# A change to a kernel

A Trainium2 kernel in raw Bass. Each change is traced through the code before it is run; then its result is given, and at the end why.

## The kernel

This version passes the check below. Parts that the changes do not touch are left out, as marked.

~~~python
from collections import namedtuple
from contextlib import ExitStack
import numpy as np
import concourse.bass as bass
from concourse import mybir
# ... lines 6 to 11 stand in the diff
P = 128
TOK = 2048
NT = TOK // P
TB = TOK // 512
C = 64
NCH = TOK // C
M = C // 2 + 1
KL = 4
NH_ = M - KL
KS = 7
HEADS, KV, HD = 16, 4, 64
FF = 512
FB = FF // P
H1, D1 = 16, 8
G4 = 4
HG = H1 // G4
VW = 16
EXP = 8
# ... lines 30 to 36 left out
FFN = [("w1", 512), ("w2", 512), ("h1", 2048), ("h2", 2048), ("w3", 512), ("s1", 4), ("s2", 4), ("hs1", 4),
       ("hs2", 4), ("s3", 1)]
ATTN = [("kw1", 512), ("qw1", 512), ("vw1", H1 * VW), ("vb1", H1 * VW), ("kb1", HG), ("qb1", HG), ("fc", 128),
# ... lines 40 to 45 stand in the diff
ln_z zT_ready hT_ready hT_first hT_second w_first w_second w2_split e_first e_second af_ready ah_ready bh_ready bf_ready hb_free diag_ready bcast_ready bcast_copied dft_ready spec_copied dc_ready qkv_ready q_copied
kv_copied kv_zero gate_ready g_ready alpha_ready pad_zero conv_step gelu_ready pw_ready pw_step y_ready
mask_ready s_ready s_max s_sub s_exp s_sum s_rcp p_ready pT_ready pT_copied o_ready o_copied aT_ready low_step
# ... lines 49 to 56 stand in the diff
            return where.enter_context(nc.sbuf_tensor(name, shape, dt))
        sem = namedtuple("Semaphores", SEMS)(*[ctx.enter_context(nc.semaphore(n)) for n in SEMS])
        ps = ctx.enter_context(nc.psum_tensor("ps", [P, 8, 512], F32))
        x = sb("x", [P, NT, P])
        z = sb("z", [P, NT, P])
# ... lines 62 to 68 stand in the diff
        sd = sb("sd", [P, NT])
        rstd = sb("rstd", [P, NT])
        silu = sb("silu", [P, 2])
        modv = sb("modv", [P, 12])
# ... lines 73 to 76 left out
        cv = sb("cv", [P, 4])
# ... lines 78 to 83 left out
        gb = sb("gb", [P, 2, P])
        hs = sb("hs", [P, FB])
        ss = sb("ss", [P, FB])
        kb_lo = sb("kb_lo", [P, HG])
# ... lines 88 to 93 stand in the diff
            spectral = ExitStack()
            with spectral:
                DW = sb("DW", [P, width(MODS)], where=spectral)
# ... lines 97 to 142 left out
        l2 = ExitStack()
# ... lines 144 to 164 stand in the diff
                views[name] = tensor[:, at:at + n]
# ... lines 166 to 172 stand in the diff
        def bank(n):
            return ps[:, n, :]
        def tiles4(ap):
            return ap.rearrange("p (t d) -> p t d", t=4)
        def cols(i, size):
            return slice(i * size, (i + 1) * size) if isinstance(i, int) else bass.ts(i, size)
        def due(count):
            return not isinstance(count, int) or count > 0
# ... lines 181 to 196 left out
        turn_at = {t: i for i, t in enumerate(turns)}
# ... lines 198 to 203 stand in the diff
            at = turn_at[what]
            return 2 * (at % 2) if at <= last_nat else at % 2
# ... lines 206 to 208 left out
        def wait_turn(engine, *what):
            at = turn_at[what]
# ... lines 211 to 230 left out
        def _(sp):
            x_tiles = x_in.rearrange("(t p) d -> p t d", p=P)
            for b in range(TB):
                sp.dma_start(x[:, 4 * b:4 * b + 4, :], x_tiles[:, 4 * b:4 * b + 4, :]).then_inc(sem.x_in, 16)
# ... lines 235 to 255 stand in the diff
            pool.wait_ge(sem.x1_ready, TB)
# ... lines 257 to 261 left out
            def fill(qb, hg):
                if not (isinstance(qb, int) and qb == 0):
                    pool.wait_ge(sem.st_ready, 64 * (4 * (qb - 1) + hg + 1))
                pool.tensor_copy(Qb[:, hg, :], Qs[:, hg, cols(qb, 512)]).then_inc(sem.q_filled, 1)
            def split_max(grp):
                at = 3 * grp
# ... lines 268 to 271 left out
                pool.tensor_scalar(mhi[:, :], mn[:, :], -1.0, None, ALU.mult).then_inc(sem.m_step, 1)
                pool.tensor_scalar(m2[:, :, 0:4], mn4, -1.0, None, ALU.mult).then_inc(sem.m_step, 1)
                pool.wait_ge(sem.m_step, at + 2)
                pool.tensor_tensor(m2[:, :, 4:8], m2[:, :, 0:4], mhi[:, :].bitcast(F32).rearrange("p (q g) -> p q g", g=G4),
                                   ALU.subtract).then_inc(sem.m_step, 1)
            for hg in range(1, HG):
                pool.wait_ge(sem.kq_done, stacks.index((1, hg, 0)) + 1)
# ... lines 279 to 281 left out
            for grp in range(1, 16):
# ... lines 283 to 288 stand in the diff
            act.dma_start(SW[:, :], spectral_in).then_inc(sem.spectral_in, 16)
# ... lines 290 to 296 left out
            def ln_out(k):
                for b in range(TB):
                    act.wait_ge(sem.zT_ready, TB * (k - 1) + b + 1)
                    act.activation(hT[:, 512 * b:512 * b + 512], bank(1 + b), ACT.Identity,
                                   bias=modv[:, 3 * k:3 * k + 1], scale=cv[:, k:k + 1]).then_inc(sem.hT_ready, 1)
                    if k != 2:
                        first = (hT0 if k == 1 else hT1)[0]
                        act.activation(first[:, 512 * b:512 * b + 512], bank(1 + b), ACT.Identity,
                                       bias=modv[:, 3 * k:3 * k + 1], scale=cv[:, k:k + 1]) \
# ... lines 306 to 309 left out
            for u in range(8):
                act.wait_ge(sem.dft_ready, u + 1)
                sp_ = spectrum(u % 4)
                act.activation(xhi[:, :, 4 * u:4 * u + 4, KS - 1:], sp_[:, :, :, KL:M], ACT.Identity,
                               scale=cv[:, 0:1]).then_inc(sem.spec_copied, 1)
# ... lines 315 to 359 left out
            act.activation(w1_[0][:, 0, :], fw["w1"], ACT.Copy).then_inc(sem.w_first, 1)
            act.activation(w1_[0][:, 1, :], fw["w2"], ACT.Copy).then_inc(sem.w_first, 1)
# ... lines 362 to 434 left out
            act.activation(U[:, :], bank(6), ACT.Copy).then_inc(sem.u_copied, 1)
# ... lines 436 to 452 stand in the diff
                act.activation(yT[:, b % 2, :], bank(2 + b % 2), ACT.Identity, bias=fcbg[:, 0:1],
# ... lines 454 to 483 stand in the diff
            pe.wait_ge(sem.silu_ready, 1)
# ... lines 485 to 490 left out
            for u in range(8):
                pe.wait_ge(sem.ln_z, 1 + 2 * (u + 1))
# ... lines 493 to 574 left out
            for n in range(2):
                pe.matmul(ps[:, 7, n * P:n * P + P], cw["ones"], diag[:, n, :], start=True, stop=True) \
                  .then_inc(sem.bcast_ready, 1)
            def z_transposes(k):
# ... lines 579 to 585 stand in the diff
            pe.wait_ge(sem.ffn_in, 16)
            pe.wait_ge(sem.bcast_copied, 2)
            def three(to, w, v, start, stop):
                pe.matmul(to, w[0], v[0], start=start, stop=False)
                pe.matmul(to, w[0], v[1], start=False, stop=False)
                return pe.matmul(to, w[1], v[0], start=False, stop=stop)
            def both(parts, *where):
                return [p[where] for p in parts]
            every = slice(None)
# ... lines 595 to 602 left out
            def ffn_hidden(tb, half):
                src, w, ready = ((act_a, h1_, sem.a_ready), (act_b, h2_, sem.b_ready))[half]
                for ob in range(FB):
                    if due(8 * tb + 4 * half + ob - 1):
                        pe.wait_ge(sem.hb_free, 8 * tb + 4 * half + ob - 1)
                    for fb in range(FB):
                        if ob == 0:
                            pe.wait_ge(ready, 4 * tb + fb + 1)
                        col = fb * FF + ob * P
# ... lines 612 to 776 left out
            for b in range(TB):
# ... lines 778 to 782 left out
                if due(b - 1):
                    pe.wait_ge(sem.fc_copied, b - 1)
# ... lines 785 to 787 left out
                pe.wait_ge(sem.fc_copied, b + 1)
                if due(b - 1):
                    pe.wait_ge(sem.aux_ready, b - 1)
                for i in range(4):
                    last = pe.transpose(ps[:, 4 + b % 2, i * P:i * P + P], yT[:, b % 2, i * P:i * P + P], ident)
# ... lines 793 to 858 stand in the diff
                for t in range(4 * b, 4 * b + 4):
                    dve.bn_stats(st[:, t, :], x[:, t, :]).then_inc(sem.stats, 1)
                dve.wait_ge(sem.stats, 32 * k + 8 * b + 4)
                for t in range(4 * b, 4 * b + 4):
                    dve.bn_aggr(mv[:, t, :], st[:, t, :]).then_inc(sem.stats, 1)
            def ln(k):
                dve.wait_ge(sem.stats, 32 * k + 32)
                dve.tensor_scalar(ve[:, :], mv[:, :, 1], 1e-5, None, ALU.add).then_inc(sem.ln_var, 1)
                dve.wait_ge(sem.ln_std, k + 1)
# ... lines 868 to 874 stand in the diff
            dve.tensor_tensor(silu[:, :], silu[:, :], dw_["c"], ALU.mult).then_inc(sem.silu_ready, 1)
# ... lines 876 to 880 left out
            dve.tensor_copy(modv[:, :], ps[:, 7, 0:12]).then_inc(sem.vec, 1)
            dve.wait_ge(sem.vec, 1)
            dve.tensor_scalar(cv[:, :], mod_cols[:, :, 1], 1.0, None, ALU.add).then_inc(sem.vec, 1)
            dve.wait_ge(sem.vec, 2)
            dve.tensor_scalar(gsgn[:, :], gate_raw, 0.0, 2.0, ALU.is_ge, ALU.mult).then_inc(sem.vec, 1)
# ... lines 886 to 1003 left out
                dve.tensor_tensor(w1_[1][:, i, :], fw[("w1", "w2")[i]], w1_[0][:, i, :].bitcast(F32),
                                  ALU.subtract).then_inc(sem.w_second, 1)
# ... lines 1006 to 1121 left out
            dve.wait_ge(sem.e_first, 1)
            dve.tensor_tensor(rw1_[1][:, :], mw["rw1"], rw1_[0][:, :].bitcast(F32), ALU.subtract) \
               .then_inc(sem.e_second, 1)
            for b in range(TB):
                dve.wait_ge(sem.yn_ready, b + 1)
                xt = x[:, 4 * b:4 * b + 4, :]
# ... lines 1128 to 1194 stand in the diff
        a = np.asarray(parts[name], np.float32)
        full = np.zeros((P, n), np.float32)
# ... lines 1197 to 1199 left out
def _constants():
# ... lines 1201 to 1211 left out
    return {
        "dft": dft, "idft": idft, "ident": np.eye(P), "ones": np.ones((P, P)),
        "mask_row": (token == blocks), "mask_col": np.tile(np.where(token > blocks, -1e30, 0.0), (1, 4)),
        "before": np.tile(np.tril(np.ones((EXP, EXP)), -1).reshape(1, -1), (P, 1)),
# ... lines 1216 to 1224 left out
    for part in range(3):
# ... lines 1226 to 1261 left out
    moe = {
        "rw1": i["L1_ffn_rw1"], "rb1": _columns(i["L1_ffn_rb1"]), "rw2": _blocks(i["L1_ffn_rw2"]),
        "rb2": np.broadcast_to(i["L1_ffn_rb2"][None], (P, EXP)),
        "ew1": i["L1_ffn_W1"].transpose(1, 0, 2).reshape(P, -1), "eb1": _columns(i["L1_ffn_b1"].reshape(-1)),
        "ew2": _blocks(i["L1_ffn_W2"].reshape(EXP * FF, P)), "eb2": i["L1_ffn_b2"],
    }
# ... lines 1268 to 1279 left out
~~~

## The check

Each version is built for the chip and then run in the instruction-level simulator with its race detector on. The run must end, and the outputs must be finite and agree with the reference within bounds. A version can fail by a data race, a semaphore race, a deadlock, NaN or inf, wrong values, a read of memory that it has not written, or a refusal by the build. The simulator fills memory that was never written with NaN and refuses most reads of bytes that still belong to an earlier tile.

## Change 1, to the kernel above

~~~diff
--- before.py
+++ after.py
@@ -6,6 +6,7 @@
 F32 = mybir.dt.float32
 F32R = mybir.dt.float32r
 BF16 = mybir.dt.bfloat16
+I32 = mybir.dt.int32
 ALU = mybir.AluOpType
 ACT = mybir.ActivationFunctionType
 AX = mybir.AxisListType.X
@@ -40,6 +41,9 @@
         ("fcb", 1)]
 MOE = [("rw1", 512), ("rb1", 4), ("rw2", 32), ("rb2", 8), ("ew1", EXP * FF), ("eb1", EXP * FB),
        ("ew2", EXP * FF), ("eb2", 128)]
+ROUTER = [("rw1", 512), ("rb1", 4), ("rw2", 32), ("rb2", 8), ("eb2", 128)]
+TILES = TOK * 2 // 512 + EXP - 1
+ROW = 132
 def width(pack):
     return sum(n for _, n in pack)
 SEMS = """x_in consts_in mods_in spectral_in ffn_in attn_in moe_in silu_sig silu_ready mod_ready vec stats ln_var ln_std
@@ -49,8 +53,10 @@
 yT_ready yT_copied idft_ready x1_ready u_ready t_ready ug_ready a_ready h_ready b_ready w3_ready w3_scaled
 x2_ready kq_ready kq_hi kq_done v_ready v_copied q_filled busy_done bank_ready bank_read rows_read m_top m_step
 first_filled mrow_in st_ready exp_done pv_ready u_copied u_zero u_rcp oT_ready oT_copied fc_ready
-fc_copied yn_ready x3_ready rh_ready rh_copied sc_ready sc_copied scT_ready gt_step gtT_ready gtT_copied
-b2_ready acc_step eh_ready eh_copied ey_ready acc_ready out_ready out_done aux_ready""".split()
+fc_copied yn_ready aux_ready zero_set buf_zero index_made index_real lower_made row_pads row_ids row_twin eb2_scaled rh_ready rh_copied
+sc_ready sc_read pick_step picked gate_exp gate_step prod_made gated place_ready placed slot_ready sent count_ready tab_step
+gtT_ready gtT_copied b2_ready base_ready base_out w1_in w2_in b1_in rows_in w1_hi w1_lo gT_ready gh_ready hh_ready gl_ready
+eh_ready eh_copied ey_ready target_ready scaled added""".split()
 def adaln_pair(nc, x_in, consts_in, mods_in, spectral_in, ffn_in, attn_in, moe_in, out):
     with ExitStack() as ctx:
         def sb(name, shape, dt=F32, where=ctx):
@@ -62,7 +68,7 @@
         hT = sb("hT", [P, TOK])
         CW = sb("CW", [P, width(CONSTS)])
         AW = sb("AW", [P, width(ATTN)])
-        MW = sb("MW", [P, width(MOE)])
+        MW = sb("MW", [P, width(ROUTER)])
         st = sb("st", [P, NT, 6])
         mv = sb("mv", [P, NT, 2])
         ve = sb("ve", [P, NT])
@@ -88,6 +94,11 @@
         qb_lo = sb("qb_lo", [P, HG])
         kb_one = sb("kb_one", [P, HG])
         fcbg = sb("fcbg", [P, 1])
+        zeros = sb("zeros", [P, 12 * ROW])
+        index = sb("index", [P, 173], I32)
+        index_f = sb("index_f", [P, 173])
+        lower = sb("lower", [P, P])
+        buf = nc.dram_tensor("buf", (P * ROW, ROW), F32).ap()
         l0 = ExitStack()
         with l0:
             FW = sb("FW", [P, width(FFN)], where=l0)
@@ -144,21 +155,50 @@
         with l2:
             hT1 = [sb(f"hT1_{i}", [P, TOK], F32R, where=l2) for i in range(2)]
             rw1_ = [sb(f"rw1_{i}", [P, FF], F32R, where=l2) for i in range(2)]
-            ew1_ = [sb(f"ew1_{i}", [P, EXP * FF], F32R, where=l2) for i in range(2)]
             OnT = sb("OnT", [P, 2, 512], where=l2)
             yT = sb("yT", [P, 2, 512], where=l2)
-            rh = sb("rh", [P, FB, 512], where=l2)
-            eh = sb("eh", [P, 2, FB, 512], where=l2)
-            scT = sb("scT", [8, 512], where=l2)
-            sc = sb("sc", [P, 4, 8], where=l2)
-            cmp = sb("cmp", [P, 4, 8, 8], where=l2)
-            tie = sb("tie", [P, 4, 8, 8], where=l2)
-            rank = sb("rank", [P, 4, 8], where=l2)
+            zx = sb("zx", [P, NT, 2, ROW], where=l2)
+            rh = sb("rh", [P, 2, FB, 512], where=l2)
+            sc = sb("sc", [P, NT, EXP], where=l2)
+            cmp = sb("cmp", [P, 4, EXP, EXP], where=l2)
+            tie = sb("tie", [P, 4, EXP, EXP], where=l2)
+            rank = sb("rank", [P, 4, EXP], where=l2)
+            chosen = sb("chosen", [P, NT, 2, EXP], where=l2)
+            picks = sb("picks", [P, NT, EXP], where=l2)
+            run = sb("run", [P, TB + 1, EXP], where=l2)
+            part = sb("part", [P, EXP], where=l2)
             top = sb("top", [P, 4], where=l2)
             gs = sb("gs", [P, 4], where=l2)
-            gate = sb("gate", [P, 4, 8], where=l2)
-            gtT = sb("gtT", [8, 512], where=l2)
-            acc = sb("acc", [P, 4, P], where=l2)
+            gate = sb("gate", [P, NT, EXP], where=l2)
+            prod = sb("prod", [P, 4, 2, EXP], where=l2)
+            slot_f = sb("slot_f", [P, 4, 2], where=l2)
+            slot = sb("slot", [P, NT, 2], I32, where=l2)
+            tiles_of = sb("tiles_of", [P, EXP], where=l2)
+            over = sb("over", [P, EXP, 4], where=l2)
+            tri = sb("tri", [P, EXP, EXP], where=l2)
+            starts = sb("starts", [P, EXP], where=l2)
+            ends = sb("ends", [P, EXP], where=l2)
+            past = sb("past", [P, TILES, EXP], where=l2)
+            past_tiles = sb("past_tiles", [P, TILES, EXP], where=l2)
+            expert_f = sb("expert_f", [P, TILES], where=l2)
+            first_f = sb("first_f", [P, TILES], where=l2)
+            place_f = sb("place_f", [P, TILES], where=l2)
+            expert = sb("expert", [P, TILES], I32, where=l2)
+            place = sb("place", [P, TILES], I32, where=l2)
+            gtT = sb("gtT", [8, 2, 512], where=l2)
+            eb2g = sb("eb2g", [EXP, P], where=l2)
+            w1 = sb("w1", [P, 2, FF], where=l2)
+            w1h = sb("w1h", [P, 2, FF], F32R, where=l2)
+            w1l = sb("w1l", [P, 2, FF], F32R, where=l2)
+            w2 = sb("w2", [P, 2, FF], where=l2)
+            b1 = sb("b1", [P, 2, FB], where=l2)
+            gz = sb("gz", [P, 2, 4, ROW], where=l2)
+            target = sb("target", [P, 2, 4], I32, where=l2)
+            gh = sb("gh", [P, 2, 512], where=l2)
+            ghh = sb("ghh", [P, 2, 512], F32R, where=l2)
+            ghl = sb("ghl", [P, 2, 512], F32R, where=l2)
+            eh = sb("eh", [P, 2, FB, 512], where=l2)
+            ye = sb("ye", [P, 2, 4, P], where=l2)
         def columns(tensor, pack):
             at, views = 0, {}
             for name, n in pack:
@@ -166,7 +206,7 @@
                 at += n
             return views
         cw, dw_, sw, fw, aw, mw = (columns(t, p) for t, p in ((CW, CONSTS), (DW, MODS), (SW, SPECTRAL), (FW, FFN),
-                                                              (AW, ATTN), (MW, MOE)))
+                                                              (AW, ATTN), (MW, ROUTER)))
         ident = cw["ident"]
         def wide(ap, shape, axis):
             return ap.unsqueeze(axis).broadcast_to(shape)
@@ -198,6 +238,10 @@
         last_nat = max(turn_at[t] for t in turns if t[0] == "nat")
         def score(n):
             return bank((4, 5, 7)[n % 3])
+        token_at, choice_at, tile_at, limit_at, base_at = 0, 16, 18, 33, 37
+        lower_at = 45
+        w1_at = width(MOE[:4])
+        b1_at, w2_at, b2_at = width(MOE[:5]), width(MOE[:6]), width(MOE[:7])
         def up_bank(fb):
             return bank((0, 1, 4, 5)[fb])
         def turn_bank(*what):
@@ -235,21 +279,53 @@
             sp.dma_start(CW[:, :], consts_in).then_inc(sem.consts_in, 16)
             sp.dma_start(FW[:, :], ffn_in).then_inc(sem.ffn_in, 16)
             sp.dma_start(AW[:, :], attn_in).then_inc(sem.attn_in, 16)
-            sp.dma_start(MW[:, :], moe_in).then_inc(sem.moe_in, 16)
+            sp.dma_start(MW[:, 0:w1_at], moe_in[:, 0:w1_at]).then_inc(sem.moe_in, 16)
+            sp.dma_start(MW[:, w1_at:w1_at + P], moe_in[:, b2_at:b2_at + P]).then_inc(sem.moe_in, 16)
+            sp.wait_ge(sem.zero_set, 1)
+            buf_rows = buf.rearrange("(p r) d -> p (r d)", p=P)
             for grp in range(16):
                 sp.wait_ge(sem.rows_read, grp + 1)
                 for part in range(2):
                     sp.dma_start(Qb[24 + part:P:32, grp % 4, :].bitcast(F32), mT[4 * part:4 * part + 4, :].bitcast(F32)) \
                       .then_inc(sem.mrow_in, 16)
+                if 2 <= grp < 13:
+                    sp.dma_start(buf_rows[:, 12 * ROW * (grp - 2):12 * ROW * (grp - 1)], zeros[:, :]).then_inc(sem.buf_zero, 16)
             out_tiles = out.rearrange("(t p) d -> p t d", p=P)
             for b in range(TB):
-                sp.wait_ge(sem.x3_ready, b + 1)
-                sp.dma_start(out_tiles[:, 4 * b:4 * b + 4, :], x[:, 4 * b:4 * b + 4, :]).then_inc(sem.out_done, 16)
-            sp.wait_ge(sem.out_done, 16 * TB)
+                sp.wait_ge(sem.base_ready, b + 1)
+                sp.dma_start(out_tiles[:, 4 * b:4 * b + 4, :], x[:, 4 * b:4 * b + 4, :]).then_inc(sem.base_out, 16)
+            quads = buf.rearrange("(p q) d -> p q d", q=4)
+            sp.wait_ge(sem.tab_step, 13)
+            sp.wait_ge(sem.sent, 16 * 2 * NT)
+            for i in range(TILES):
+                e = sp.value_load(expert[0:1, i:i + 1], min_val=0, max_val=EXP - 1)
+                r = sp.value_load(place[0:1, i:i + 1], min_val=0, max_val=4 * EXP)
+                if i > 1:
+                    sp.wait_ge(sem.scaled, 4 * (i - 1))
+                sp.dma_start(gz[:, i % 2, :, :], quads[bass.ds(r * P, P), :, :]).then_inc(sem.rows_in, 16)
+                if i > 1:
+                    sp.wait_ge(sem.w1_lo, i - 1)
+                sp.dma_start(w1[:, i % 2, :], moe_in[:, bass.ds(e * FF + w1_at, FF)]).then_inc(sem.w1_in, 16)
+                if i > 1:
+                    sp.wait_ge(sem.eh_copied, 4 * (i - 1))
+                sp.dma_start(b1[:, i % 2, :], moe_in[:, bass.ds(e * FB + b1_at, FB)]).then_inc(sem.b1_in, 16)
+                if i > 1:
+                    sp.wait_ge(sem.ey_ready, i - 1)
+                sp.dma_start(w2[:, i % 2, :], moe_in[:, bass.ds(e * FF + w2_at, FF)]).then_inc(sem.w2_in, 16)
+            sp.wait_ge(sem.added, 64 * TILES)
         @block_.gpsimd
         def _(pool):
             pool.memset(xhi[:, :, :, 0:KS - 1], 0.0).then_inc(sem.pad_zero, 1)
             pool.memset(Kp[:, :, :, :], 0.0).then_inc(sem.kv_zero, 1)
+            pool.memset(zeros[:, :], 0.0).then_inc(sem.zero_set, 1)
+            pool.iota(index[:, token_at:token_at + NT], [[P, NT]], base=-TOK, channel_multiplier=1).then_inc(sem.index_made, 1)
+            pool.iota(index[:, choice_at:choice_at + 2], [[1, 2]], base=0, channel_multiplier=0).then_inc(sem.index_made, 1)
+            pool.iota(index[:, tile_at:tile_at + TILES], [[1, TILES]], base=0, channel_multiplier=0).then_inc(sem.index_made, 1)
+            pool.iota(index[:, limit_at:limit_at + 4], [[512, 4]], base=0, channel_multiplier=0).then_inc(sem.index_made, 1)
+            pool.iota(index[:, base_at:base_at + EXP], [[TOK, EXP]], base=0, channel_multiplier=0).then_inc(sem.index_made, 1)
+            pool.iota(index[:, lower_at:lower_at + P], [[1, P]], base=0, channel_multiplier=-1).then_inc(sem.index_made, 1)
+            pool.wait_ge(sem.index_made, 6)
+            pool.tensor_copy(index_f[:, :], index[:, :]).then_inc(sem.index_real, 1)
             pool.wait_ge(sem.mods_in, 16)
             pool.tensor_copy(mrow[:, :], dw_["mask_row"][0:32, :]).then_inc(sem.mask_ready, 1)
             pool.tensor_copy(mcol[:, :], dw_["mask_col"][0:32, :]).then_inc(sem.mask_ready, 1)
@@ -283,6 +359,43 @@
                 split_max(grp)
                 if grp <= 12:
                     fill((grp - 1) // 4 + 1, (grp - 1) % 4)
+            pool.wait_ge(sem.index_real, 1)
+            pool.wait_ge(sem.yn_ready, 1)
+            for c in range(2):
+                pool.tensor_copy(zx[:, :, c, P], index_f[:, token_at:token_at + NT]).then_inc(sem.row_ids, 1)
+                pool.memset(zx[:, :, c, P + 2:ROW], 0.0).then_inc(sem.row_pads, 1)
+            for b in range(TB):
+                pool.wait_ge(sem.ln_z, 17 * 3 + 1 + 4 * (b + 1))
+                pool.tensor_copy(zx[:, 4 * b:4 * b + 4, 1, 0:P], zx[:, 4 * b:4 * b + 4, 0, 0:P]).then_inc(sem.row_twin, 1)
+            pool.wait_ge(sem.row_ids, 2)
+            pool.wait_ge(sem.row_pads, 2)
+            pool.wait_ge(sem.row_twin, TB)
+            pool.wait_ge(sem.buf_zero, 16 * 11)
+            for b in range(TB):
+                pool.wait_ge(sem.slot_ready, b + 1)
+                pool.wait_ge(sem.gated, b + 1)
+                for t in range(4 * b, 4 * b + 4):
+                    for c in range(2):
+                        pool.indirect_dma_start(buf[:, :], bass.IndirectOffsetOnAxis(slot[:, t, c:c + 1], 0), zx[:, t, c, :], None,
+                                                bounds_check=EXP * TOK - 1, oob_is_err=False).then_inc(sem.sent, 16)
+            def first_weights(i):
+                pool.wait_ge(sem.w1_in, 16 * (i + 1))
+                if i > 1:
+                    pool.wait_ge(sem.eh_ready, 4 * (i - 1))
+                pool.tensor_copy(w1h[:, i % 2, :], w1[:, i % 2, :]).then_inc(sem.w1_hi, 1)
+            first_weights(0)
+            first_weights(1)
+            pool.wait_ge(sem.base_out, 16 * TB)
+            for i in range(TILES):
+                pool.wait_ge(sem.target_ready, i + 1)
+                pool.wait_ge(sem.scaled, 4 * (i + 1))
+                if i:
+                    pool.wait_ge(sem.added, 64 * i)
+                for q in range(4):
+                    pool.indirect_dma_start(out[:, :], bass.IndirectOffsetOnAxis(target[:, i % 2, q:q + 1], 0), ye[:, i % 2, q, :], None,
+                                            bounds_check=TOK - 1, oob_is_err=False, compute_op=ALU.add).then_inc(sem.added, 16)
+                if i + 2 < TILES:
+                    first_weights(i + 2)
         @block_.scalar
         def _(act):
             act.dma_start(DW[:, :], mods_in).then_inc(sem.mods_in, 16)
@@ -436,17 +549,12 @@
             def fc_in(b):
                 act.wait_ge(sem.oT_ready, b + 1)
                 act.activation(OnT[:, b % 2, :], bank(b % 2), ACT.Copy).then_inc(sem.oT_copied, 1)
-            act.wait_ge(sem.moe_in, 16)
+            act.wait_ge(sem.moe_in, 32)
             act.activation(rw1_[0][:, :], mw["rw1"], ACT.Copy).then_inc(sem.e_first, 1)
-            def split_experts(e):
-                act.activation(ew1_[0][:, e * FF:e * FF + FF], mw["ew1"][:, e * FF:e * FF + FF], ACT.Copy) \
-                   .then_inc(sem.e_first, 1)
             fc_in(0)
             for b in range(TB):
                 if b + 1 < TB:
                     fc_in(b + 1)
-                for e in range(2 * b, 2 * b + 2):
-                    split_experts(e)
                 act.wait_ge(sem.fc_ready, b + 1)
                 if due(b - 1):
                     act.wait_ge(sem.yn_ready, b - 1)
@@ -454,30 +562,48 @@
                                scale=gv[:, 2:3]).then_inc(sem.fc_copied, 1)
             ln_std(3)
             ln_out(3)
-            def moe(tb):
+            def router(tb):
+                if tb > 1:
+                    act.wait_ge(sem.sc_ready, tb - 1)
                 for fb in range(FB):
                     act.wait_ge(sem.rh_ready, 4 * tb + fb + 1)
-                    act.activation(rh[:, fb, :], up_bank(fb), ACT.Relu, bias=mw["rb1"][:, fb:fb + 1]) \
+                    act.activation(rh[:, tb % 2, fb, :], up_bank(fb), ACT.Relu, bias=mw["rb1"][:, fb:fb + 1]) \
                        .then_inc(sem.rh_copied, 1)
-                def hidden(e):
-                    for fb in range(FB):
-                        act.wait_ge(sem.eh_ready, 32 * tb + 4 * e + fb + 1)
-                        col = e * FB + fb
-                        act.activation(eh[:, e % 2, fb, :], up_bank(fb), ACT.Relu,
-                                       bias=mw["eb1"][:, col:col + 1]).then_inc(sem.eh_copied, 1)
-                act.wait_ge(sem.sc_ready, tb + 1)
-                act.activation(scT[:, :], ps[0:8, 6, :], ACT.Copy).then_inc(sem.sc_copied, 1)
-                hidden(0)
-                hidden(1)
-                act.wait_ge(sem.gt_step, 13 * tb + 8)
-                act.activation(gate[:, :, :], sc[:, :, :], ACT.Exp).then_inc(sem.gate_ready, 1)
+            def gate_exps(tb):
+                act.wait_ge(sem.gate_step, 5 * tb + 1)
+                act.activation(gate[:, cols(tb, 4), :], sc[:, cols(tb, 4), :], ACT.Exp).then_inc(sem.gate_exp, 1)
+            router(0)
+            router(1)
+            for tb in range(TB):
+                gate_exps(tb)
+                if tb + 2 < TB:
+                    router(tb + 2)
+            for tb in range(TB):
                 act.wait_ge(sem.gtT_ready, tb + 1)
-                act.activation(gtT[:, :], ps[0:8, 6, :], ACT.Copy).then_inc(sem.gtT_copied, 1)
-                for e in range(2, EXP):
-                    hidden(e)
-            moe(0)
-            with act.Fori(1, TB) as tb:
-                moe(tb)
+                if tb > 1:
+                    act.wait_ge(sem.b2_ready, tb - 1)
+                act.activation(gtT[:, tb % 2, :], ps[0:8, 6 + tb % 2, :], ACT.Copy).then_inc(sem.gtT_copied, 1)
+            def rows_in(i):
+                act.wait_ge(sem.gT_ready, i + 1)
+                if i > 1:
+                    act.wait_ge(sem.gl_ready, i - 1)
+                act.activation(gh[:, i % 2, :], bank(6 + i % 2), ACT.Identity, bias=modv[:, 9:10], scale=cv[:, 3:4]) \
+                   .then_inc(sem.gh_ready, 1)
+                if i > 1:
+                    act.wait_ge(sem.eh_ready, 4 * (i - 1))
+                act.activation(ghh[:, i % 2, :], bank(6 + i % 2), ACT.Identity, bias=modv[:, 9:10], scale=cv[:, 3:4]) \
+                   .then_inc(sem.hh_ready, 1)
+            rows_in(0)
+            for i in range(TILES):
+                act.wait_ge(sem.b1_in, 16 * (i + 1))
+                if i > 1:
+                    act.wait_ge(sem.ey_ready, i - 1)
+                for fb in range(FB):
+                    act.wait_ge(sem.eh_ready, 4 * i + fb + 1)
+                    act.activation(eh[:, i % 2, fb, :], up_bank(fb), ACT.Relu, bias=b1[:, i % 2, fb:fb + 1]) \
+                       .then_inc(sem.eh_copied, 1)
+                if i + 1 < TILES:
+                    rows_in(i + 1)
         @block_.tensor
         def _(pe):
             pe.wait_ge(sem.mods_in, 16)
@@ -579,7 +705,8 @@
                 for b in range(TB):
                     pe.wait_ge(sem.ln_z, 17 * k + 1 + 4 * (b + 1))
                     for i in range(4):
-                        last = pe.transpose(ps[:, 1 + b, i * P:i * P + P], z[:, 4 * b + i, :], ident)
+                        src = z[:, 4 * b + i, :] if k < 3 else zx[:, 4 * b + i, 0, 0:P]
+                        last = pe.transpose(ps[:, 1 + b, i * P:i * P + P], src, ident)
                     last.then_inc(sem.zT_ready, 1)
                 pe.wait_ge(sem.hT_ready, TB * k)
             z_transposes(1)
@@ -793,66 +920,109 @@
                 last.then_inc(sem.yn_ready, 1)
             z_transposes(3)
             pe.wait_ge(sem.hT_first, 2 * TB)
-            pe.wait_ge(sem.e_second, 1 + EXP)
+            pe.wait_ge(sem.e_second, 1)
             pe.wait_ge(sem.hT_second, 2 * TB)
-            def moe(tb):
+            def router(tb):
                 v = both(hT1, every, cols(tb, 512))
                 for fb in range(FB):
                     if due(tb):
-                        pe.wait_ge(sem.eh_copied, 32 * tb - 3 + fb)
+                        pe.wait_ge(sem.rh_copied, 4 * (tb - 1) + fb + 1)
                     three(up_bank(fb), both(rw1_, every, slice(fb * P, fb * P + P)), v, True, True) \
                         .then_inc(sem.rh_ready, 1)
-                if due(tb):
-                    pe.wait_ge(sem.gtT_copied, tb)
-                for fb in range(FB):
-                    pe.wait_ge(sem.rh_copied, 4 * tb + fb + 1)
-                    last = pe.matmul(ps[0:8, 6, :], mw["rw2"][:, fb * EXP:fb * EXP + EXP], rh[:, fb, :],
-                                     start=(fb == 0), stop=(fb == FB - 1))
+            def router_scores(tb):
+                pe.wait_ge(sem.rh_copied, 4 * tb + 4)
+                if tb > 1:
+                    pe.wait_ge(sem.sc_read, tb - 1)
+                for qt in range(4):
+                    for fb in range(FB):
+                        last = pe.matmul(ps[:, 6 + tb % 2, qt * EXP:qt * EXP + EXP], rh[:, tb % 2, fb, qt * P:qt * P + P],
+                                         mw["rw2"][:, fb * EXP:fb * EXP + EXP], start=(fb == 0), stop=(fb == FB - 1))
                 last.then_inc(sem.sc_ready, 1)
-                def up(e):
-                    for fb in range(FB):
-                        if due(32 * tb + 4 * e + fb - 3):
-                            pe.wait_ge(sem.eh_copied, 32 * tb + 4 * e + fb - 3)
-                        col = e * FF + fb * P
-                        three(up_bank(fb), both(ew1_, every, slice(col, col + P)), v, True, True) \
-                            .then_inc(sem.eh_ready, 1)
-                def down(e):
-                    pe.wait_ge(sem.eh_copied, 32 * tb + 4 * e + 4)
-                    if due(4 * (8 * tb + e - 1)):
-                        pe.wait_ge(sem.acc_step, 4 * (8 * tb + e - 1))
-                    for qt in range(4):
-                        for fb in range(FB):
-                            col = e * FF + fb * P
-                            last = pe.matmul(ps[:, 2 + e % 2, qt * P:qt * P + P],
-                                             eh[:, e % 2, fb, qt * P:qt * P + P], mw["ew2"][:, col:col + P],
-                                             start=(fb == 0), stop=(fb == FB - 1))
-                    last.then_inc(sem.ey_ready, 1)
-                up(0)
-                pe.wait_ge(sem.sc_copied, tb + 1)
+            def places(tb):
+                pe.wait_ge(sem.picked, tb + 1)
+                if tb > 1:
+                    pe.wait_ge(sem.placed, tb - 1)
+                to = ps[:, 2 + tb % 2, 0:4 * EXP].rearrange("p (q e) -> p q e", e=EXP)
+                pe.matmul(to, cw["ones"][0:1, :], wide(index_f[0:1, base_at:base_at + EXP], [1, 4, EXP], 1),
+                          start=True, stop=False, skip_group_check=True)
+                pe.matmul(to, lower[:, :], picks[:, 4 * tb:4 * tb + 4, :], start=False, stop=False, skip_group_check=True)
+                for q in range(3):
+                    pe.matmul(to[:, q + 1:4, :], cw["ones"], wide(picks[:, 4 * tb + q, :], [P, 3 - q, EXP], 1),
+                              start=False, stop=False, skip_group_check=True)
+                pe.matmul(to, cw["ones"], wide(run[:, tb, :], [P, 4, EXP], 1), start=False, stop=True,
+                          skip_group_check=True).then_inc(sem.place_ready, 1)
+            def bias_sums(tb):
+                pe.wait_ge(sem.gated, tb + 1)
+                pe.wait_ge(sem.sc_read, TB)
+                if tb > 1:
+                    pe.wait_ge(sem.gtT_copied, tb - 1)
                 for qt in range(4):
-                    last = pe.matmul(ps[:, 6, qt * 8:qt * 8 + 8], scT[:, qt * P:qt * P + P], ident[0:8, 0:8],
-                                     start=True, stop=True)
-                last.then_inc(sem.scT_ready, 1)
-                up(1)
-                down(0)
-                pe.wait_ge(sem.gt_step, 13 * tb + 13)
+                    last = pe.transpose(ps[0:8, 6 + tb % 2, qt * P:qt * P + P], gate[:, 4 * tb + qt, :], ident)
+                last.then_inc(sem.gtT_ready, 1)
+                pe.wait_ge(sem.gtT_copied, tb + 1)
+                if tb > 1:
+                    pe.wait_ge(sem.base_ready, tb - 1)
                 for qt in range(4):
-                    last = pe.transpose(ps[0:8, 6, qt * P:qt * P + P], gate[:, qt, :], ident)
-                last.then_inc(sem.gtT_ready, 1)
-                up(2)
-                pe.wait_ge(sem.gtT_copied, tb + 1)
-                for qt in range(4):
-                    last = pe.matmul(ps[:, 7, qt * P:qt * P + P], gtT[:, qt * P:qt * P + P], mw["eb2"][0:8, :],
+                    last = pe.matmul(ps[:, 4 + tb % 2, qt * P:qt * P + P], gtT[:, tb % 2, qt * P:qt * P + P], eb2g[:, :],
                                      start=True, stop=True)
                 last.then_inc(sem.b2_ready, 1)
-                down(1)
-                for e in range(3, EXP):
-                    up(e)
-                    down(e - 1)
-                down(EXP - 1)
-            moe(0)
-            with pe.Fori(1, TB) as tb:
-                moe(tb)
+            router(0)
+            router(1)
+            router_scores(0)
+            router(2)
+            router_scores(1)
+            pe.wait_ge(sem.lower_made, 1)
+            pe.wait_ge(sem.index_real, 1)
+            places(0)
+            router(3)
+            router_scores(2)
+            places(1)
+            router_scores(3)
+            places(2)
+            places(3)
+            pe.matmul(ps[:, 0, 0:EXP], cw["ones"], run[:, TB, :], start=True, stop=True).then_inc(sem.count_ready, 1)
+            pe.wait_ge(sem.eb2_scaled, 1)
+            for tb in range(TB):
+                bias_sums(tb)
+            pe.wait_ge(sem.rh_copied, 4 * TB)
+            for _ in range(30):
+                pe.matmul(bank(1), hT1[0][:, 0:P], hT1[0][:, 0:512], start=True, stop=True)
+            def turn_rows(i):
+                pe.wait_ge(sem.rows_in, 16 * (i + 1))
+                if i > 1:
+                    pe.wait_ge(sem.hh_ready, i - 1)
+                for q in range(4):
+                    last = pe.transpose(ps[:, 6 + i % 2, q * P:q * P + P], gz[:, i % 2, q, 0:P], ident)
+                last.then_inc(sem.gT_ready, 1)
+            def up(i):
+                pe.wait_ge(sem.w1_lo, i + 1)
+                pe.wait_ge(sem.gl_ready, i + 1)
+                for fb in range(FB):
+                    if i:
+                        pe.wait_ge(sem.eh_copied, 4 * (i - 1) + fb + 1)
+                    at = slice(fb * P, fb * P + P)
+                    three(up_bank(fb), (w1h[:, i % 2, at], w1l[:, i % 2, at]), (ghh[:, i % 2, :], ghl[:, i % 2, :]), True, True) \
+                        .then_inc(sem.eh_ready, 1)
+            def down(i):
+                pe.wait_ge(sem.w2_in, 16 * (i + 1))
+                pe.wait_ge(sem.eh_copied, 4 * i + 4)
+                if i > 1:
+                    pe.wait_ge(sem.scaled, 4 * (i - 1))
+                for q in range(4):
+                    for fb in range(FB):
+                        last = pe.matmul(ps[:, 2 + i % 2, q * P:q * P + P], eh[:, i % 2, fb, q * P:q * P + P],
+                                         w2[:, i % 2, fb * P:fb * P + P], start=(fb == 0), stop=(fb == FB - 1))
+                last.then_inc(sem.ey_ready, 1)
+            pe.wait_ge(sem.gtT_copied, TB)
+            turn_rows(0)
+            pe.wait_ge(sem.base_ready, TB)
+            pe.wait_ge(sem.tab_step, 1)
+            pe.wait_ge(sem.placed, TB)
+            for i in range(TILES):
+                up(i)
+                if i + 1 < TILES:
+                    turn_rows(i + 1)
+                down(i)
         @block_.vector
         def _(dve):
             def ln_stats(k, b):
@@ -868,7 +1038,8 @@
                 dve.reciprocal(rstd[:, :], sd[:, :]).then_inc(sem.ln_z, 1)
                 dve.wait_ge(sem.ln_z, 17 * k + 1)
                 for t in range(NT):
-                    dve.tensor_scalar(z[:, t, :], x[:, t, :], mv[:, t, 0:1], rstd[:, t:t + 1],
+                    to = z[:, t, :] if k < 3 else zx[:, t, 0, 0:P]
+                    dve.tensor_scalar(to, x[:, t, :], mv[:, t, 0:1], rstd[:, t:t + 1],
                                       ALU.subtract, ALU.mult).then_inc(sem.ln_z, 1)
             dve.wait_ge(sem.mods_in, 16)
             dve.wait_ge(sem.silu_sig, 1)
@@ -1128,67 +1299,129 @@
                 dve.tensor_tensor(xt, tiles4(bank(4 + b % 2)), xt, ALU.add).then_inc(sem.aux_ready, 1)
                 dve.wait_ge(sem.aux_ready, b + 1)
                 ln_stats(3, b)
-                for e in range(2 * b, 2 * b + 2):
-                    at = slice(e * FF, e * FF + FF)
-                    dve.wait_ge(sem.e_first, e + 2)
-                    dve.tensor_tensor(ew1_[1][:, at], mw["ew1"][:, at], ew1_[0][:, at].bitcast(F32), ALU.subtract) \
-                       .then_inc(sem.e_second, 1)
             ln(3)
             second_parts(3)
-            def moe(tb):
-                ranks = [P, 4, EXP, EXP]
-                dve.wait_ge(sem.scT_ready, tb + 1)
-                dve.tensor_tensor(sc[:, :, :], ps[:, 6, 0:32].rearrange("p (q e) -> p q e", e=EXP),
-                                    wide(mw["rb2"], [P, 4, EXP], 1), ALU.add).then_inc(sem.gt_step, 1)
-                dve.wait_ge(sem.gt_step, 13 * tb + 1)
-                other, own = wide(sc[:, :, :], ranks, 2), wide(sc[:, :, :], ranks, 3)
-                dve.tensor_tensor(cmp[:, :, :, :], other, own, ALU.is_gt).then_inc(sem.gt_step, 1)
-                dve.wait_ge(sem.gt_step, 13 * tb + 2)
-                dve.tensor_tensor(tie[:, :, :, :], other, own, ALU.is_equal).then_inc(sem.gt_step, 1)
-                dve.wait_ge(sem.gt_step, 13 * tb + 3)
-                before = wide(cw["before"].rearrange("p (e j) -> p e j", e=EXP), ranks, 1)
-                dve.tensor_tensor(tie[:, :, :, :], tie[:, :, :, :], before, ALU.mult).then_inc(sem.gt_step, 1)
-                dve.wait_ge(sem.gt_step, 13 * tb + 4)
-                dve.tensor_tensor(cmp[:, :, :, :], cmp[:, :, :, :], tie[:, :, :, :], ALU.add).then_inc(sem.gt_step, 1)
-                dve.wait_ge(sem.gt_step, 13 * tb + 5)
-                dve.tensor_reduce(rank[:, :, :], cmp[:, :, :, :], AX, ALU.add).then_inc(sem.gt_step, 1)
-                dve.wait_ge(sem.gt_step, 13 * tb + 6)
-                dve.tensor_reduce(top[:, :], sc[:, :, :], AX, ALU.max).then_inc(sem.gt_step, 1)
-                dve.wait_ge(sem.gt_step, 13 * tb + 7)
-                dve.tensor_tensor(sc[:, :, :], sc[:, :, :], wide(top[:, :], [P, 4, EXP], 2), ALU.subtract).then_inc(sem.gt_step, 1)
-                dve.wait_ge(sem.gt_step, 13 * tb + 8)
-                dve.tensor_scalar(rank[:, :, :], rank[:, :, :], 2.0, None, ALU.is_lt).then_inc(sem.gt_step, 1)
-                dve.wait_ge(sem.gt_step, 13 * tb + 9)
-                dve.wait_ge(sem.gate_ready, tb + 1)
-                dve.tensor_tensor(gate[:, :, :], gate[:, :, :], rank[:, :, :], ALU.mult).then_inc(sem.gt_step, 1)
-                dve.wait_ge(sem.gt_step, 13 * tb + 10)
-                dve.tensor_reduce(gs[:, :], gate[:, :, :], AX, ALU.add).then_inc(sem.gt_step, 1)
-                dve.wait_ge(sem.gt_step, 13 * tb + 11)
-                dve.reciprocal(gs[:, :], gs[:, :]).then_inc(sem.gt_step, 1)
-                dve.wait_ge(sem.gt_step, 13 * tb + 12)
-                dve.tensor_tensor(gate[:, :, :], gate[:, :, :], wide(gs[:, :], [P, 4, EXP], 2), ALU.mult).then_inc(sem.gt_step, 1)
-                dve.wait_ge(sem.gt_step, 13 * tb + 13)
+            dve.wait_ge(sem.index_real, 1)
+            dve.tensor_scalar(lower[:, :], index_f[:, lower_at:lower_at + P], 0.0, None, ALU.is_gt).then_inc(sem.lower_made, 1)
+            dve.tensor_tensor(eb2g[:, :], mw["eb2"][0:EXP, :], gb[0:EXP, 1, :], ALU.mult).then_inc(sem.eb2_scaled, 1)
+            dve.memset(run[:, 0, :], 0.0).then_inc(sem.pick_step, 1)
+            def pick(tb):
+                at, ranks, mine = 9 * tb + 1, [P, 4, EXP, EXP], cols(tb, 4)
+                dve.wait_ge(sem.sc_ready, tb + 1)
+                dve.tensor_tensor(sc[:, mine, :], ps[:, 6 + tb % 2, 0:4 * EXP].rearrange("p (q e) -> p q e", e=EXP),
+                                  wide(mw["rb2"], [P, 4, EXP], 1), ALU.add).then_inc(sem.sc_read, 1)
+                dve.wait_ge(sem.sc_read, tb + 1)
+                other, own = wide(sc[:, mine, :], ranks, 2), wide(sc[:, mine, :], ranks, 3)
+                dve.tensor_tensor(cmp[:, :, :, :], other, own, ALU.is_gt).then_inc(sem.pick_step, 1)
+                dve.tensor_tensor(tie[:, :, :, :], other, own, ALU.is_equal).then_inc(sem.pick_step, 1)
+                dve.wait_ge(sem.pick_step, at + 2)
+                earlier = wide(cw["before"].rearrange("p (e j) -> p e j", e=EXP), ranks, 1)
+                dve.tensor_tensor(tie[:, :, :, :], tie[:, :, :, :], earlier, ALU.mult).then_inc(sem.pick_step, 1)
+                dve.wait_ge(sem.pick_step, at + 3)
+                dve.tensor_tensor(cmp[:, :, :, :], cmp[:, :, :, :], tie[:, :, :, :], ALU.add).then_inc(sem.pick_step, 1)
+                dve.wait_ge(sem.pick_step, at + 4)
+                dve.tensor_reduce(rank[:, :, :], cmp[:, :, :, :], AX, ALU.add).then_inc(sem.pick_step, 1)
+                dve.wait_ge(sem.pick_step, at + 5)
+                dve.tensor_tensor(chosen[:, mine, :, :], wide(rank[:, :, :], [P, 4, 2, EXP], 2),
+                                  index_f[:, choice_at:choice_at + 2].unsqueeze(1).unsqueeze(3).broadcast_to([P, 4, 2, EXP]),
+                                  ALU.is_equal).then_inc(sem.pick_step, 1)
+                dve.tensor_scalar(picks[:, mine, :], rank[:, :, :], 2.0, None, ALU.is_lt).then_inc(sem.pick_step, 1)
+                dve.wait_ge(sem.pick_step, at + 7)
+                dve.tensor_reduce(part[:, :], picks[:, mine, :].rearrange("p q e -> p e q"), AX, ALU.add).then_inc(sem.pick_step, 1)
+                dve.wait_ge(sem.pick_step, at + 8)
+                dve.tensor_tensor(run[:, tb + 1, :], run[:, tb, :], part[:, :], ALU.add).then_inc(sem.picked, 1)
+                dve.tensor_reduce(top[:, :], sc[:, mine, :], AX, ALU.max).then_inc(sem.pick_step, 1)
+            def gates(tb):
+                at, mine = 5 * tb, cols(tb, 4)
+                dve.wait_ge(sem.pick_step, 9 * tb + 10)
+                dve.tensor_tensor(sc[:, mine, :], sc[:, mine, :], wide(top[:, :], [P, 4, EXP], 2), ALU.subtract).then_inc(sem.gate_step, 1)
+                dve.wait_ge(sem.gate_exp, tb + 1)
+                dve.tensor_tensor(gate[:, mine, :], gate[:, mine, :], picks[:, mine, :], ALU.mult).then_inc(sem.gate_step, 1)
+                dve.wait_ge(sem.gate_step, at + 2)
+                dve.tensor_reduce(gs[:, :], gate[:, mine, :], AX, ALU.add).then_inc(sem.gate_step, 1)
+                dve.wait_ge(sem.gate_step, at + 3)
+                dve.reciprocal(gs[:, :], gs[:, :]).then_inc(sem.gate_step, 1)
+                dve.wait_ge(sem.gate_step, at + 4)
+                dve.tensor_tensor(gate[:, mine, :], gate[:, mine, :], wide(gs[:, :], [P, 4, EXP], 2), ALU.mult).then_inc(sem.gate_step, 1)
+                dve.wait_ge(sem.gate_step, at + 5)
+                wide_gate = wide(gate[:, mine, :], [P, 4, 2, EXP], 2)
+                dve.tensor_tensor(prod[:, :, :, :], chosen[:, mine, :, :], wide_gate, ALU.mult).then_inc(sem.prod_made, 1)
+                dve.wait_ge(sem.prod_made, 2 * tb + 1)
+                dve.tensor_reduce(zx[:, mine, :, P + 1], prod[:, :, :, :], AX, ALU.add).then_inc(sem.gated, 1)
+            def slots(tb):
+                mine = cols(tb, 4)
+                dve.wait_ge(sem.gated, tb + 1)
+                dve.wait_ge(sem.place_ready, tb + 1)
+                to = ps[:, 2 + tb % 2, 0:4 * EXP].rearrange("p (q e) -> p q e", e=EXP)
+                dve.tensor_tensor(prod[:, :, :, :], chosen[:, mine, :, :], wide(to, [P, 4, 2, EXP], 2), ALU.mult).then_inc(sem.prod_made, 1)
+                dve.wait_ge(sem.prod_made, 2 * tb + 2)
+                dve.tensor_reduce(slot_f[:, :, :], prod[:, :, :, :], AX, ALU.add).then_inc(sem.placed, 1)
+                dve.wait_ge(sem.placed, tb + 1)
+                dve.tensor_copy(slot[:, mine, :], slot_f[:, :, :]).then_inc(sem.slot_ready, 1)
+            dve.wait_ge(sem.pick_step, 1)
+            for tb in range(TB):
+                pick(tb)
+                gates(tb)
+                slots(tb)
+            dve.wait_ge(sem.count_ready, 1)
+            dve.tensor_tensor(over[:, :, :], wide(ps[:, 0, 0:EXP], [P, EXP, 4], 2),
+                              wide(index_f[:, limit_at:limit_at + 4], [P, EXP, 4], 1), ALU.is_gt).then_inc(sem.tab_step, 1)
+            dve.wait_ge(sem.tab_step, 1)
+            dve.tensor_reduce(tiles_of[:, :], over[:, :, :], AX, ALU.add).then_inc(sem.tab_step, 1)
+            dve.wait_ge(sem.tab_step, 2)
+            dve.tensor_tensor(tri[:, :, :], wide(tiles_of[:, :], [P, EXP, EXP], 1),
+                              cw["before"].rearrange("p (e j) -> p e j", e=EXP), ALU.mult).then_inc(sem.tab_step, 1)
+            dve.wait_ge(sem.tab_step, 3)
+            dve.tensor_reduce(starts[:, :], tri[:, :, :], AX, ALU.add).then_inc(sem.tab_step, 1)
+            dve.wait_ge(sem.tab_step, 4)
+            dve.tensor_tensor(ends[:, :], starts[:, :], tiles_of[:, :], ALU.add).then_inc(sem.tab_step, 1)
+            dve.wait_ge(sem.tab_step, 5)
+            numbers = index_f[:, tile_at:tile_at + TILES]
+            dve.tensor_tensor(past[:, :, :], wide(ends[:, :], [P, TILES, EXP], 1), wide(numbers, [P, TILES, EXP], 2),
+                              ALU.is_le).then_inc(sem.tab_step, 1)
+            dve.wait_ge(sem.tab_step, 6)
+            dve.tensor_reduce(expert_f[:, :], past[:, :, :], AX, ALU.add).then_inc(sem.tab_step, 1)
+            dve.tensor_tensor(past_tiles[:, :, :], past[:, :, :], wide(tiles_of[:, :], [P, TILES, EXP], 1), ALU.mult) \
+               .then_inc(sem.tab_step, 1)
+            dve.wait_ge(sem.tab_step, 8)
+            dve.tensor_reduce(first_f[:, :], past_tiles[:, :, :], AX, ALU.add).then_inc(sem.tab_step, 1)
+            dve.wait_ge(sem.tab_step, 9)
+            dve.tensor_tensor(first_f[:, :], numbers, first_f[:, :], ALU.subtract).then_inc(sem.tab_step, 1)
+            dve.wait_ge(sem.tab_step, 10)
+            dve.scalar_tensor_tensor(out=place_f[:, :], in0=expert_f[:, :], scalar=4.0, in1=first_f[:, :],
+                                     op0=ALU.mult, op1=ALU.add).then_inc(sem.tab_step, 1)
+            dve.wait_ge(sem.tab_step, 11)
+            dve.tensor_scalar(place[:, :], place_f[:, :], 4.0 * EXP, None, ALU.min).then_inc(sem.tab_step, 1)
+            dve.tensor_scalar(expert[:, :], expert_f[:, :], EXP - 1.0, None, ALU.min).then_inc(sem.tab_step, 1)
+            for tb in range(TB):
                 dve.wait_ge(sem.b2_ready, tb + 1)
-                dve.tensor_copy(acc[:, :, :], tiles4(bank(7))).then_inc(sem.acc_ready, 1)
-                for e in range(EXP):
-                    dve.wait_ge(sem.ey_ready, 8 * tb + e + 1)
-                    if e == 0:
-                        dve.wait_ge(sem.acc_ready, tb + 1)
-                    else:
-                        dve.wait_ge(sem.acc_step, 4 * (8 * tb + e))
-                    for qt in range(4):
-                        dve.scalar_tensor_tensor(out=acc[:, qt, :], in0=ps[:, 2 + e % 2, qt * P:qt * P + P],
-                                                 scalar=gate[:, qt, e:e + 1], in1=acc[:, qt, :],
-                                                 op0=ALU.mult, op1=ALU.add).then_inc(sem.acc_step, 1)
-                dve.wait_ge(sem.acc_step, 4 * (8 * tb + 8))
-                dve.tensor_tensor(acc[:, :, :], acc[:, :, :], wide(gb[:, 1, :], [P, 4, P], 1), ALU.mult).then_inc(sem.out_ready, 1)
-                dve.wait_ge(sem.out_ready, tb + 1)
                 xt = x[:, cols(tb, 4), :]
-                dve.tensor_tensor(xt, xt, acc[:, :, :], ALU.add).then_inc(sem.x3_ready, 1)
-                dve.wait_ge(sem.x3_ready, tb + 1)
-            moe(0)
-            with dve.Fori(1, TB) as tb:
-                moe(tb)
+                dve.tensor_tensor(xt, tiles4(bank(4 + tb % 2)), xt, ALU.add).then_inc(sem.base_ready, 1)
+            def second_weights(i):
+                dve.wait_ge(sem.w1_hi, i + 1)
+                if i > 1:
+                    dve.wait_ge(sem.eh_ready, 4 * (i - 1))
+                dve.tensor_tensor(w1l[:, i % 2, :], w1[:, i % 2, :], w1h[:, i % 2, :].bitcast(F32), ALU.subtract) \
+                   .then_inc(sem.w1_lo, 1)
+            def second_rows(i):
+                dve.wait_ge(sem.hh_ready, i + 1)
+                dve.wait_ge(sem.gh_ready, i + 1)
+                dve.tensor_tensor(ghl[:, i % 2, :], gh[:, i % 2, :], ghh[:, i % 2, :].bitcast(F32), ALU.subtract) \
+                   .then_inc(sem.gl_ready, 1)
+            second_weights(0)
+            second_rows(0)
+            for i in range(TILES):
+                if i + 1 < TILES:
+                    second_weights(i + 1)
+                    second_rows(i + 1)
+                if i > 1:
+                    dve.wait_ge(sem.added, 64 * (i - 1))
+                dve.tensor_scalar(target[:, i % 2, :], gz[:, i % 2, :, P], float(TOK), None, ALU.add).then_inc(sem.target_ready, 1)
+                dve.wait_ge(sem.ey_ready, i + 1)
+                for q in range(4):
+                    dve.scalar_tensor_tensor(out=ye[:, i % 2, q, :], in0=ps[:, 2 + i % 2, q * P:q * P + P],
+                                             scalar=gz[:, i % 2, q, P + 1:P + 2], in1=gb[:, 1, :],
+                                             op0=ALU.mult, op1=ALU.mult).then_inc(sem.scaled, 1)
 def _pack(pack, parts):
     cols = []
     for name, n in pack:
~~~

### Trace

1. Hunks in order.
- `I32`, `ROUTER`, `TILES` = 2048·2//512+8−1 = 15, `ROW` = 132; semaphore list rewritten.
- `MW` shrinks to 684 columns.
- New outer tensors `zeros`, `index`, `index_f`, `lower`; DRAM `buf` of 16896×132.
- `l2`: `ew1_`, `scT`, `acc` go; `zx`, routing tables, two-slot `w1`, `w1h`, `w1l`, `w2`, `b1`, `gz`, `target`, `gh`, `ghh`, `ghl`, `ye` come.
- Column offsets into `index` and `moe_in`.
- SP: two `moe_in` loads, zeroing of `buf`, base store, tile loop with `value_load`.
- Pool: iotas, `zx` fill, scatter into `buf`, accumulating scatter into `out`.
- ACT, PE, DVE: router, pick, places, tile table, expert loop; banks 0–7.

2. Offsets and sizes. `index` columns: 0–15, 16–17, 18–32, 33–36, 37–44, 45–172; 173 in all, each written by an iota before the `index_made` ≥ 6 copy. `buf` row per partition: 132·132 = 17424 = 11·1584, and `grp` 2..12 gives 11 DMAs, matching `buf_zero` ≥ 176. `place` ≤ 32, so `quads[r*P ...]` ends at 33·128 = 4224 = 16896/4. Slots are e·2048 + position ≤ 16383; tile 32 stays zero, and its `target` is 0+2048, above `bounds_check=TOK - 1`, so it is skipped. Gate there is 0, values finite.

3. Space: l2 adds `zx` 16.9 KiB, `rh` 8 KiB more, about 45 KiB of slots; it drops `ew1_` 32 KiB, and `MW` drops 32 KiB. Outer growth is about 8.2 KiB against that 32 KiB. No overflow shows; the l0 sizes are left out.

4. Semaphores. `x3_ready`, `out_done`, `gt_step`, `scT_ready`, `acc_*` are removed with all printed users. About 30 net names are added; the total cannot be counted, since parts of `SEMS` are left out.

5. `moe_in` now carries two DMAs. ACT waits 32, so `rw1_[0]` and everything downstream of `e_first` sees both. DVE reads `mw["eb2"]` after `e_first` ≥ 1; closed by that wait. Other waits on `moe_in` would stand in omitted lines.

6. `zx` lifetime. It lives in `l2`; Pool writes columns P and P+2.. after `yn_ready` ≥ 1, a PE increment issued after the attention matmuls in program order. DVE writes `zx[:, t, 0, 0:P]` in `ln(3)`, after `yn_ready` ≥ 4. Column P+1 comes from `gates`. The scatter waits `row_ids`, `row_pads`, `row_twin`, `gated`, `slot_ready`: all 132 columns of both copies are written first.

7. DVE same-engine reuse in `pick`/`gates`. `at` = 1, 10, 19, 28; nine `pick_step` increments per trip, `gates` waits 9·tb+10, which is the last. `run[:, tb+1]` increments `picked`; `pick(tb+1)` reads it after `slots(tb)` waited `place_ready` ≥ tb+1, which follows PE's `picked` wait. `prod` rewrite in `slots` follows `gated`; rewrite in next `gates` follows `placed`. `sc` subtract follows the `top` reduce by its wait. `run[:, TB]` is read by PE after `places(3)` waited `picked` ≥ 4.

8. Banks in the router phase. Banks 1, 4 were read by `ln_out(3)`; PE passed `hT_ready`, `hT_first`, `hT_second`. Count matmul to bank 0: `router_scores(3)` waited `rh_copied` ≥ 16. Banks 6/7 alternate with `sc_read`, then `gtT_copied`; banks 4/5 with `base_ready`. Banks 2/3 with `placed`. In `router_scores` each `qt` group finishes before the next `start`, so cleared bits hurt nothing. In `places` one `start` covers all 32 columns.

9. Deadlock check. ACT: router0, router1, exp0, router2 (`sc_ready` ≥ 1), exp1, router3 (≥ 2). PE `places(0)` needs `picked` 1, from `sc_ready` 1; `router(3)` needs `rh_copied` 9..12 from ACT router2, after exp0, after `gate_step` 1. No cycle. Expert loop, i=0: PE `up(0)`, `turn_rows(1)`, `down(0)`; DVE `second_rows(1)` needs `hh_ready` 2, from ACT `rows_in(1)` after `gT_ready` 2; then `scaled` after `ey_ready` 1. SP i=2 waits `scaled` 4, `w1_lo` 1; Pool `first_weights(2)` follows its i=0 scatters. It advances; the final `added` = 64·15.

10. `target` reads `gz[:, i%2, :, P]`: DVE knows `rows_in` through `hh_ready`. SP overwrites that slot after `scaled` ≥ 4(i+1), incremented by later DVE instructions on the same FIFO queue. `target` and `ye` rewrite waits `added` ≥ 64(i−1); Pool holds each tile's scatters until `added` ≥ 64·i, so 64, 128, … are exact.

11. `rows_in`: can DMA 1 help meet the wait for DMA 0? For i = 0 and i = 1 SP has no wait (`if i > 1`), so the loads into `gz[:, 0]` and `gz[:, 1]` are in flight together, each `.then_inc(sem.rows_in, 16)`. PE `turn_rows(0)` does `pe.wait_ge(sem.rows_in, 16 * (i + 1))` = 16. The Trainium skill, page "DMA: Bandwidth & Descriptors", states that HWDGE completion is not FIFO per issuing engine, and that with two DMAs on one semaphore the later one's engine completions can fill the count. Nothing orders DMA 1's issue after the wait for 16. The wait can be met by different increments.

12. Same pattern elsewhere: `w1_in` (Pool waits 16 while loads 0 and 1 fly), `b1_in` and `w2_in`. Later trips too: load i is released by `w1_lo` ≥ i−1, not by completion of load i−1. Against this, the passing code has four `x_in` DMAs on one semaphore from SP; its waits are left out, so whether it waits partial counts is unknown. All these DMAs are SP-issued with 128 partitions, so each uses the same 16 rings in order, and per-engine increments are strongly ordered; still, engine A's second increment can stand in for engine B's first.

13. Scatter into `buf`: 32 indirect DMAs name `buf[:, :]` with no mutual wait; their rows are distinct slots. Four scatters per tile into `out` hit distinct tokens, since a token chooses an expert once. SP reads `buf` after `sent` ≥ 512; `out` accumulation follows `base_out` ≥ 64. A detector judging by whole declared range would flag these; the Trainium skill does not say.

14. Operands: Pool touches no PSUM; DVE instructions take one PSUM input each; int32 outputs come from exact small floats. `value_load` runs 30 times on SP; register use is not shown.

15. Weighing. Arithmetic, bounds, banks and liveness close. The open fault on printed lines is the partial wait on shared DMA semaphores (`w1_in`, `rows_in`, `b1_in`, `w2_in`) for trips 0 and 1, present on every schedule, met first at `first_weights(0)` or `turn_rows(0)`. A report on overlapping indirect writes would come earlier but depends on unstated behaviour. Forecast: a semaphore race, with a data-race report or a pass as the alternatives.

Verdict before the run: it fails with a semaphore race (chance of passing: 33 in 100).

### Result

The version failed with a semaphore race.

~~~text
SemaphoreRace: SP (I-199) increments semaphore 234:rows_in from 16 to 32 and is not ordered after PE (I-12716)'s wait for it >= 16, which can be met by SP (I-155) (incremented it to 16) and also by this update: on hardware the wait may pass after either.
~~~

## Trying a fix

Step 11 names it: SP I-155 and I-199 are the `gz` loads of trips 0 and 1, PE I-12716 the wait for 16 in `turn_rows(0)`. Step 12's `w1_in`, `b1_in` and `w2_in` share it. Each load must follow its predecessor's completion; a wait in SP supplies that without new semaphores.

~~~diff
--- before.py
+++ after.py
@@ -303,13 +303,21 @@
                 if i > 1:
                     sp.wait_ge(sem.scaled, 4 * (i - 1))
+                if i:
+                    sp.wait_ge(sem.rows_in, 16 * i)
                 sp.dma_start(gz[:, i % 2, :, :], quads[bass.ds(r * P, P), :, :]).then_inc(sem.rows_in, 16)
                 if i > 1:
                     sp.wait_ge(sem.w1_lo, i - 1)
+                if i:
+                    sp.wait_ge(sem.w1_in, 16 * i)
                 sp.dma_start(w1[:, i % 2, :], moe_in[:, bass.ds(e * FF + w1_at, FF)]).then_inc(sem.w1_in, 16)
                 if i > 1:
                     sp.wait_ge(sem.eh_copied, 4 * (i - 1))
+                if i:
+                    sp.wait_ge(sem.b1_in, 16 * i)
                 sp.dma_start(b1[:, i % 2, :], moe_in[:, bass.ds(e * FB + b1_at, FB)]).then_inc(sem.b1_in, 16)
                 if i > 1:
                     sp.wait_ge(sem.ey_ready, i - 1)
+                if i:
+                    sp.wait_ge(sem.w2_in, 16 * i)
                 sp.dma_start(w2[:, i % 2, :], moe_in[:, bass.ds(e * FF + w2_at, FF)]).then_inc(sem.w2_in, 16)
             sp.wait_ge(sem.added, 64 * TILES)
~~~

Before load i, SP sees all 16·i of that semaphore, so no increment of load i can stand in for an earlier one, on any trip. Each new wait needs only loads already issued, hence no deadlock, and neither space nor the semaphore count grows. Slots stay double-buffered. The main risk is a fault hidden until now: the indirect writes into `buf` and `out`, or the values of the expert loop. The traced waits there close, so a pass is the likelier end. Chance of passing: 74 in 100.

The patched version passed the check.

The pass bears out the cause; the patched version was not run on a chip. The patch cures the fault on `rows_in`, `w1_in`, `b1_in` and `w2_in` but adds more order than needed: two loads of one kind are never in flight together. One semaphore per slot would keep that overlap. No run tested one of the four added waits alone, so `rows_in` is the single one of the four that a message named.

## Why change 1 failed

The rule comes from the Trainium skill, page "DMA: Bandwidth & Descriptors": each DMA engine posts its own +1, so two DMAs in flight on one semaphore can fill each other's count. An increment is safe when it is ordered after the wait, or after the increments that the wait counted. Before the change one DMA filled `MW` and ACT waited for its full 16. A chip could be harmed: PE might transpose `gz[:, 0]` partly landed (not run).

The trace in hindsight. Step 11 decided it, and step 12 named the siblings `w1_in`, `b1_in` and `w2_in`.

Step 12's "Later trips too" is false for `w1_in`, which it cites, and for `rows_in`. From trip 2 on SP first passes `sp.wait_ge(sem.scaled, 4 * (i - 1))`. DVE makes that count only after `second_weights(i - 1)` and `second_rows(i - 1)`, and these follow Pool's wait for `w1_in` and PE's wait for `rows_in` at 16·i. Load i of these two kinds is thus ordered after the wait for load i−1, and only trip 1 is exposed. For `b1_in` and `w2_in` no such order exists, and the later trips are exposed as well.

Step 3, "about 45 KiB of slots": the two-slot tensors listed in step 1 total 37056 bytes, 36.2 KiB. Its other two sizes are bytes read as KiB: `zx` takes 16896 bytes, 16.5 KiB rather than 16.9, and the outer growth is 8232 bytes, 8.0 KiB rather than 8.2.

Step 4, "parts of `SEMS` are left out": the list is printed in full, 147 names, under the 256 per NeuronCore.

Step 13's doubt is settled for the checker: the patched version keeps both indirect scatters unchanged and passes. Step 14's register doubt is settled for the build, since the version was built and simulated. Step 15's either-or resolves to `rows_in`.

Steps 3, 5 and 12 rested partly on left-out lines: the l0 sizes, other `moe_in` waits, the `x_in` waits.

To carry over. When a change adds double-buffered DMA loads counted on one semaphore, and each load has its own wait rather than one wait for the total, check that each load is issued only after the wait for the previous load's count has passed, or after that load has completed, starting with the first trips that `if i > 1` leaves unguarded. If two are to be in flight, give each slot its own semaphore.
